# A change to a kernel

A Trainium2 kernel in raw Bass. Each change is traced through the code before it is run; then its result is given, and at the end why.

## The reference

~~~python
import numpy as np
import jax
import jax.numpy as jnp
def _softmax(x, axis=-1):
    return jax.nn.softmax(x, axis=axis)
def _gelu(x):
    return jax.nn.gelu(x, approximate=True)
def _silu(x):
    return jax.nn.silu(x)
def _sigmoid(x):
    return jax.nn.sigmoid(x)
def _layernorm(x, axis=-1, eps=1e-05):
    m = jnp.mean(x, axis=axis, keepdims=True)
    v = jnp.var(x, axis=axis, keepdims=True)
    return (x - m) / jnp.sqrt(v + eps)
def _scatter_add(tgt, idx, src, axis=0):
    return tgt.at[idx].add(src)
def _segment_sum(src, seg, n):
    return jax.ops.segment_sum(src, seg, n)
kernel_name = 'mk_adj_preln_d1_adj_r2_48ab88'
def setup_inputs(seed: int=0):
    np.random.seed(seed)
    _w = jnp.asarray
    def _rec_inputs():
        import jax
        import jax.numpy as jnp
        _gk = jax.random.key(seed)
        x = -0.0005207 + 1.001 * jax.random.normal(jax.random.fold_in(_gk, 1), (8192, 128), jnp.float32)
        _w = (1.0 + jnp.arange(8192, dtype=jnp.float32)) ** (-0.5)
        _w = _w / _w.mean()
        _pij = jnp.clip(0.00195312 * _w[:, None] * _w[None, :], 0.0, 1.0)
        _a = jax.random.uniform(jax.random.fold_in(_gk, 2), (8192, 8192)) < _pij
        adj = _a.astype(jnp.int32)
        return (x, adj)
    x, adj = _rec_inputs()
    def _L0_gnn_setup():
        import jax, jax.numpy as jnp
        import numpy as np
        ALPHA = 0.2
        NEG_INF = -9000000000000000.0
        key = jax.random.key(seed)
        k1, k2, k3, k4 = jax.random.split(key, 4)
        N, F_in, F_out = (4096, 128, 128)
        x = jax.random.normal(k1, (N, F_in), dtype=jnp.float32)
        adj = jax.random.randint(k2, (N, N), 0, 2, dtype=jnp.int32)
        W = jax.random.normal(k3, (F_in, F_out), dtype=jnp.float32) * (1.0 / np.sqrt(F_in))
        a = jax.random.normal(k4, (2 * F_out, 1), dtype=jnp.float32) * 0.05
        return {'x': x, 'adj': adj, 'W': W, 'a': a}
    _L0_gnn_all = _L0_gnn_setup()
    _L0_gnn_in = {k: v for k, v in _L0_gnn_all.items() if k in ('W', 'a')}
    del _L0_gnn_all
    return {'x': x, 'adj': adj, 'L0_gnn_W': _L0_gnn_in['W'], 'L0_gnn_a': _L0_gnn_in['a']}
def reference(x, adj, L0_gnn_W, L0_gnn_a):
    import jax
    import jax.numpy as jnp
    def _L0_gnn_ref(x, adj, W, a):
        import jax, jax.numpy as jnp
        import numpy as np
        ALPHA = 0.2
        NEG_INF = -9000000000000000.0
        h = x @ W
        F_out = h.shape[1]
        a1 = a[:F_out, 0]
        a2 = a[F_out:, 0]
        s1 = h @ a1
        s2 = h @ a2
        e = jax.nn.leaky_relu(s1[:, None] + s2[None, :], negative_slope=ALPHA)
        scores = jnp.where(adj > 0, e, NEG_INF)
        attention = jax.nn.softmax(scores, axis=1)
        h_prime = attention @ h
        return jax.nn.elu(h_prime)
    h = jnp.maximum(_layernorm(x, axis=-1), 0.0)
    x = x + _L0_gnn_ref(h, adj, L0_gnn_W, L0_gnn_a)
    return x
_drawn_inputs = setup_inputs
def setup_inputs(seed=0):
    import zlib
    import numpy as np
    out = dict(_drawn_inputs(seed))
    spreads = {}
    factors = {}
    for name, (base, spread) in spreads.items():
        noise = np.random.default_rng([zlib.crc32(name.encode()), seed]).standard_normal(out[name].shape)
        drawn = base * np.exp(spread * noise) if base else spread * noise
        out[name] = jnp.asarray(drawn.astype(out[name].dtype))
    for name, factor in factors.items():
        out[name] = (out[name] * factor).astype(out[name].dtype)
    return out
~~~

## The kernel

This version passes the check below. Parts that the changes do not touch are left out, as marked.

~~~python
import concourse.bass as bass
from concourse import mybir
from contextlib import ExitStack
dt = mybir.dt
ALU = mybir.AluOpType
ACT = mybir.ActivationFunctionType
AX = mybir.AxisListType
RMAX = bass.bass_isa.ReduceOp.max
ALPHA = 0.2
EPS = 1e-5
PLUS, MINUS = 0x20, 0x10
NOEDGE = PLUS | MINUS
PLUS4, MINUS4 = PLUS * 0x01010101, MINUS * 0x01010101
MINUS_RESCALE = 4.0
FP16_TOP = 32768.0
def build(nc, x, adj, W, a, out):
    N, F = x.shape
    P = 128
    NB = N // P
    NQ = 4
    QC = N // NQ
    NH = 2
    CC = QC // NH
    NS = 4
    NT = CC // 128
    NK = 4
    NJ = NH * NT * NK
    NI = NB // 2
    CH = 2 * NH
# ... lines 30 to 37 stand in the diff
    with ctx:
        def sb(name, shape, d):
            return ctx.enter_context(nc.sbuf_tensor(name, shape, d))
        def bank(name):
            return ctx.enter_context(nc.psum_tensor(name, [P, 512], f32))
        def sem(name):
            return ctx.enter_context(nc.semaphore(name))
        raw = sb("raw", [P, CH * NS * CC], dt.int32)
        noedge = sb("noedge", [P, NH, NS * CC], dt.uint8)
        code = sb("code", [P, NH, NS * CC], dt.int8)
        minus = sb("minus", [P, NH, NS * CW], u32)
        plus = sb("plus", [P, NH, NS * CW], u32)
        uv = sb("uv", [P, NJ, 4 * R], f16)
        s2row = sb("s2row", [P, QC], f32)
# ... lines 52 to 56 left out
        mean_h = sb("mean_h", [P, F], f32)
        scaled_plus = sb("scaled_plus", [P, 2, 2 * R], f32)
        both = sb("both", [P, 2, 2 * R], f32)
        sums = sb("sums", [P, 2, R], f32)
        empty = sb("empty", [P, 2], f32)
        den = sb("den", [P, 2], f32)
        rden = sb("rden", [P, 2], f32)
        rscale = sb("rscale", [P, 2], f32)
        ident = sb("ident", [P, P], f32)
        sel = sb("sel", [P, NS, NQ, 32], f32)
        ones = sb("ones", [P, P], f32)
        w_sb = sb("w_sb", [P, F], f32)
# ... lines 69 to 107 stand in the diff
        ones_ready = sem("ones_ready")
        weights_step = sem("weights_step")
        pe_weights = sem("pe_weights")
        bound_root = sem("bound_root")
        stats_step = sem("stats_step")
        var_ready = sem("var_ready")
# ... lines 114 to 122 stand in the diff
        s2_copied = sem("s2_copied")
        s2_step = sem("s2_step")
        s2max_ready = sem("s2max_ready")
        bexp_ready = sem("bexp_ready")
# ... lines 127 to 134 stand in the diff
        noedge_dve = sem("noedge_dve")
        noedge_act = sem("noedge_act")
# ... lines 137 to 139 left out
        masks_ready = sem("masks_ready")
        chunk_summed = sem("chunk_summed")
# ... lines 142 to 149 left out
        result_stored = sem("result_stored")
        FINISH_STEPS = 10
# ... lines 152 to 175 stand in the diff
                for q in range(CH):
                    sp.wait_ge(noedge_dve, CH * n + q - CH + 1)
                    sp.wait_ge(noedge_act, CH * n + q - CH + 1)
                    load_adj(sp, n, q, (0, 1))
            load_iteration(1)
            with sp.Fori(2, NI) as n:
                load_iteration(n)
                sp.wait_ge(result_ready, n - 1)
                sp.dma_start(out_tiles[:, bass.ds(2 * n - 4, 2), :], result[:, :, :])\
                    .then_inc(result_stored, 16)
                sp.dma_start(xres[:, :, :], x_tiles[:, bass.ds(2 * n - 2, 2), :]).then_inc(xres_landed, 16)
            sp.wait_ge(result_ready, NI - 1)
            sp.dma_start(out_tiles[:, NB - 4:NB - 2, :], result[:, :, :]).then_inc(result_stored, 16)
            sp.dma_start(xres[:, :, :], x_tiles[:, NB - 2:NB, :]).then_inc(xres_landed, 16)
            sp.wait_ge(result_ready, NI)
            sp.dma_start(out_tiles[:, NB - 2:NB, :], result[:, :, :]).then_inc(result_stored, 16)
            sp.wait_ge(result_stored, 16 * NI)
        @block.gpsimd
        def _(pool):
            pool.memset(ident[:, :], 0.0).then_inc(ident_ready, 1)
            pool.wait_ge(ident_ready, 1)
            pool.affine_select(out=ident[:, :], in_=ident[:, :], compare_op=ALU.not_equal, fill=1.0,
                               base=0, pattern=[[-1, P]], channel_multiplier=1).then_inc(ident_ready, 1)
            pool.wait_ge(ident_ready, 2)
# ... lines 200 to 232 stand in the diff
                    load_adj(act, *load, (2, 3))
# ... lines 234 to 251 stand in the diff
            def fetch_factors(pair):
                act.activation(a_now[:, :], a_plus[:, bass.ds(2 * pair, 2)], ACT.Copy)\
                    .then_inc(pair_factors, 1)
# ... lines 255 to 314 stand in the diff
                chunk(n, 0, load=(n, 2))
                fetch_factors(n - 1)
                scale_plus(n - 1, 0)
# ... lines 318 to 325 left out
            act.wait_ge(plus_scaled, NB - 2)
# ... lines 327 to 331 left out
        def _(dve):
            dve.memset(ones[:, :], 1.0).then_inc(ones_ready, 1)
# ... lines 334 to 349 stand in the diff
                step[0] += 1
# ... lines 351 to 360 stand in the diff
                dve.tensor_tensor(ln[:, 3, part], mean_e, mean_o, ALU.add)
                dve.tensor_tensor(ln[:, 4, part], mean_e, mean_o, ALU.subtract)
                after(dve.tensor_tensor(ln[:, 5, part], m2_e, m2_o, ALU.add))
                dve.tensor_scalar(ln[:, 0, part], ln[:, 3, part], 0.5, None, ALU.mult)
                dve.tensor_scalar(ln[:, 5, part], ln[:, 5, part], 1.0 / F, EPS, ALU.mult, ALU.add)
# ... lines 366 to 456 stand in the diff
                dve.scalar_tensor_tensor(both[:, par, :], acc_minus[par][:, 0:2 * R], a_minus[:, bass.ds(b, 1)],
                                         scaled_plus[:, par, :], ALU.mult, ALU.add).then_inc(both_added, 1)
                dve.wait_ge(both_added, b + 1)
                dve.tensor_tensor(sums[:, par, :], both[:, par, 0:R], both[:, par, R:2 * R],
                                  ALU.add).then_inc(sums_ready, 1)
            def finish(pair):
                base = FINISH_STEPS * pair
                dve.wait_ge(sums_ready, 2 * pair + 2)
                dve.tensor_scalar(empty[:, :], sums[:, :, F], 0.0, None, ALU.is_equal).then_inc(finish_step, 1)
                dve.scalar_tensor_tensor(den[:, :], sums[:, :, F], 0.0, sums[:, :, F],
                                         ALU.is_equal, ALU.add).then_inc(finish_step, 1)
# ... lines 468 to 470 left out
                dve.tensor_scalar(rscale[:, :], rden[:, :], h_bound[:, :], None, ALU.mult).then_inc(finish_step, 1)
                dve.wait_ge(finish_step, base + 4)
                for par in range(2):
                    dve.tensor_scalar(fallback[:, par, :], mean_h[:, :], empty[:, par:par + 1], None,
                                      ALU.mult).then_inc(finish_step, 1)
                dve.wait_ge(finish_step, base + 6)
                for par in range(2):
                    ins = dve.scalar_tensor_tensor(y[:, par, :], sums[:, par, 0:F], rscale[:, par:par + 1],
                                                   fallback[:, par, :], ALU.mult, ALU.add)
                ins.then_inc(finish_step, 1)
                dve.wait_ge(finish_step, base + 7)
                dve.tensor_scalar(ymin[:, :, :], y[:, :, :], 0.0, None, ALU.min).then_inc(finish_step, 1)
            def finish_elu(pair):
                base = FINISH_STEPS * pair
                dve.wait_ge(elu_exp, pair + 1)
                dve.tensor_scalar(yexp[:, :, :], yexp[:, :, :], -1.0, None, ALU.add).then_inc(finish_step, 1)
                dve.wait_ge(finish_step, base + 9)
                dve.scalar_tensor_tensor(elu1[:, :, :], y[:, :, :], 0.0, yexp[:, :, :],
                                         ALU.max, ALU.add).then_inc(finish_step, 1)
                dve.wait_ge(finish_step, base + 10)
                dve.wait_ge(xres_landed, 16 * pair + 16)
            def put_result(pair, first=False):
                if not first:
                    dve.wait_ge(result_stored, 16 * pair)
                dve.tensor_tensor(result[:, :, :], elu1[:, :, :], xres[:, :, :], ALU.add)\
                    .then_inc(result_ready, 1)
            def scaled_factors(groups):
                for gr in groups:
                    dve.wait_ge(h_mm, gr + 1)
                    if gr >= 2:
                        dve.wait_ge(low_ready, 2 * gr - 2)
                    h4 = work[gr % 4][:, :].rearrange("p (k f) -> p k f", k=NK)
                    for w in range(2):
# ... lines 504 to 523 stand in the diff
                finish_elu(n - 1)
                put_result(n - 1, first=first)
                add_minus(2 * n, 0)
# ... lines 527 to 533 left out
        @block.tensor
        def _(pe):
# ... lines 536 to 613 stand in the diff
                        pe.wait_ge(both_added, 2 * n + q // NH - 1)
                    chunk(n, q)
# ... lines 616 to 631 left out
~~~

## The check

Each version is built for the chip and then run in the instruction-level simulator with its race detector on. The run must end, and the outputs must be finite and agree with the reference within bounds. A version can fail by a data race, a semaphore race, a deadlock, NaN or inf, wrong values, a read of memory that it has not written, or a refusal by the build. The simulator fills memory that was never written with NaN and refuses most reads of bytes that still belong to an earlier tile.

## Change 1, to the kernel above

~~~diff
--- before.py
+++ after.py
@@ -30,8 +30,11 @@
     R = F + 1
     CW = CC // 4
     G = NJ // NK
+    XP = 4
+    GP = G // XP
     f32, f16, u32 = dt.float32, dt.float16, dt.uint32
     x_tiles = x.rearrange("(b p) f -> p b f", p=P)
+    x_quarters = x.rearrange("(g m p) f -> g p m f", g=NQ, p=P)
     out_tiles = out.rearrange("(b p) f -> p b f", p=P)
     adj_view = adj.rearrange("(b s a) (g h c) -> g h a b s c", s=NS, a=32, g=NQ, h=NH)
     ctx = ExitStack()
@@ -69,39 +72,45 @@
         w_t = sb("w_t", [P, F], f32)
         w_sq = sb("w_sq", [P, F], f32)
         a_sb = sb("a_sb", [P, 2], f32)
-        wa = sb("wa", [P, 2], f32)
         wa2_rep = sb("wa2_rep", [P, 32], f32)
         stats = sb("stats", [P, NB, 6], f32)
         ln = sb("ln", [P, 8, NB], f32)
-        colsum = sb("colsum", [P, 16], f32)
+        colsum = sb("colsum", [P, G], f32)
         colmean = sb("colmean", [P, 1], f32)
         colmean_rep = sb("colmean_rep", [P, P], f32)
         s1col = sb("s1col", [P, NB], f32)
-        small = sb("small", [P, 8], f32)
+        small = sb("small", [P, 12], f32)
+        wa1_row = sb("wa1_row", [P, F], f32)
+        a1_rep = sb("a1_rep", [P, P], f32)
+        s1_terms = sb("s1_terms", [P, NQ, F], f32)
+        hn_t_high = sb("hn_t_high", [P, G // 2, NK * P], f32)
         bexp = sb("bexp", [P, 2, NJ], f32)
         bscaled = sb("bscaled", [P, 2, NJ], f32)
         zmax = sb("zmax", [P, 3, NB], f32)
-        hn = sb("hn", [P, 2, 4, F], f32)
-        hn_set = sb("hn_set", [P, 4, 4 * P], f32)
-        uv32 = sb("uv32", [P, 2, 2, 4, F], f32)
+        hn = sb("hn", [P, 4, NQ, F], f32)
         slot_words = NS * CC
         raw_slot = [raw[:, q * slot_words:(q + 1) * slot_words].rearrange("p (s c) -> p s c", s=NS)
                     for q in range(CH)]
-        x_sb = uv[:, :, :].rearrange("p j c -> p (j c)")[:, 0:2 * NB * F].bitcast(f32)\
-            .rearrange("p (b f) -> p b f", f=F)
-        hn_t = raw[:, 2 * slot_words:2 * slot_words + N].bitcast(f32)
+        uv_flat = uv[:, :, :].rearrange("p j c -> p (j c)")
+        x_sb = uv_flat[:, 0:2 * NB * F].bitcast(f32).rearrange("p (m g f) -> p m g f", g=NQ, f=F)
+        low_start = 3 * NJ // 4 * 4 * R
+        hn_t_low = uv_flat[:, low_start:low_start + N].bitcast(f32).rearrange("p (m n) -> p m n", n=NK * P)
+        hn_t = [hn_t_low[:, m, :] for m in range(G // 2)] + [hn_t_high[:, m, :] for m in range(G // 2)]
+        uv32 = hn[:, :, :, :].rearrange("p (i w) k f -> p i w k f", w=2)
+        fallback, y, ymin, yexp, elu1, xres, result = [
+            hn[:, i // 2, 2 * (i % 2):2 * (i % 2) + 2, :] for i in range(7)]
         s2_turned = plus[:, :, :].rearrange("p h c -> p (h c)").bitcast(f32)\
             .rearrange("p (j a) -> p j a", a=32)
-        fallback, y, ymin, yexp, elu1, xres, result = [
-            uv32[:, i // 4, i // 2 % 2, 2 * (i % 2):2 * (i % 2) + 2, :] for i in range(7)]
         noedge_words = [noedge[:, h, :].bitcast(u32) for h in range(NH)]
         code_words = [code[:, h, :].bitcast(u32) for h in range(NH)]
         acc_plus = [bank(f"acc_plus{i}") for i in range(2)]
         acc_minus = [bank(f"acc_minus{i}") for i in range(2)]
         work = [bank(f"work{i}") for i in range(4)]
-        s1_ps, s1b_ps, mean_ps = acc_plus[0], acc_plus[1], acc_minus[0]
-        misc_ps = work[2]
-        x_landed = [sem(f"x_landed{i}") for i in range(4)]
+        s2_ps = acc_plus
+        s1b_ps = acc_minus[0][:, 0:NS * NB]
+        mean_ps = acc_minus[0][:, NS * NB:NS * NB + F]
+        misc_ps = acc_minus[1]
+        x_landed = [sem(f"x_landed{i}") for i in range(XP)]
         w_landed = sem("w_landed")
         adj_landed = [sem(f"adj_landed{q}") for q in range(CH)]
         ident_ready = sem("ident_ready")
@@ -114,9 +123,9 @@
         root_ready = sem("root_ready")
         hn_ready = sem("hn_ready")
         turned = sem("turned")
-        relu_done = sem("relu_done")
-        s1_mm = sem("s1_mm")
-        s1_copied = sem("s1_copied")
+        evac_dve = sem("evac_dve")
+        evac_act = sem("evac_act")
+        s1_step = sem("s1_step")
         s1b_mm = sem("s1b_mm")
         s1bias_ready = sem("s1bias_ready")
         s2_mm = sem("s2_mm")
@@ -127,8 +136,11 @@
         aexp_ready = sem("aexp_ready")
         mean_step = sem("mean_step")
         mean_mm = sem("mean_mm")
+        rstd_ready = sem("rstd_ready")
+        s2_part = sem("s2_part")
+        bscaled_ready = sem("bscaled_ready")
+        den_ready = sem("den_ready")
         h_mm = sem("h_mm")
-        set_ready = sem("set_ready")
         uv32_ready = sem("uv32_ready")
         high_ready = sem("high_ready")
         low_ready = sem("low_ready")
@@ -152,24 +164,31 @@
         S_ACT = 1
         S_DVE = NS - S_ACT
         block = ctx.enter_context(nc.Block())
+        def parity(n, q):
+            return q % 2 if isinstance(n, int) and n == 0 else q // NH
+        def half(n, q):
+            return q // 2 if isinstance(n, int) and n == 0 else q % NH
         def load_adj(eng, n, q, quarters):
-            b = 2 * n + q // NH
             for g in quarters:
                 eng.dma_start(raw_slot[q][32 * g:32 * g + 32, :, :],
-                              adj_view[g, q % NH, :, b, :, :]).then_inc(adj_landed[q], 16)
+                              adj_view[g, half(n, q), :, 2 * n + parity(n, q), :, :]).then_inc(adj_landed[q], 16)
+        def load_x(eng, i, quarters):
+            for g in quarters:
+                eng.dma_start(x_sb[:, GP * i:GP * (i + 1), g, :], x_quarters[g, :, GP * i:GP * (i + 1), :])\
+                    .then_inc(x_landed[i], 16)
+        def by_set(group):
+            return group.rearrange("f (k g b) -> f k g b", k=NK, g=NQ)
+        def by_node(bank_):
+            return bank_[:, :].rearrange("f (g b k) -> f k g b", g=NQ, k=NK)
         @block.sync
         def _(sp):
             sp.dma_start(w_sb[:, :], W).then_inc(w_landed, 16)
             for i in range(2):
                 sp.dma_start(a_sb[:, i:i + 1], a[i * F:(i + 1) * F, :]).then_inc(w_landed, 16)
-            for i in range(4):
-                part = slice(i * NB // 4, (i + 1) * NB // 4)
-                sp.dma_start(x_sb[:, part, :], x_tiles[:, part, :]).then_inc(x_landed[i], 16)
-            load_adj(sp, 0, 0, (0, 1))
-            load_adj(sp, 0, 1, (0, 1))
-            sp.wait_ge(set_ready, G)
-            load_adj(sp, 0, 2, (0, 1))
-            load_adj(sp, 0, 3, (0, 1))
+            for i in range(XP):
+                load_x(sp, i, (0, 1))
+            for q in range(CH):
+                load_adj(sp, 0, q, (0, 1))
             sp.wait_ge(low_ready, 2 * G)
             sp.dma_start(xres[:, :, :], x_tiles[:, 0:2, :]).then_inc(xres_landed, 16)
             def load_iteration(n):
@@ -200,33 +219,29 @@
             for s in range(NS):
                 for g in range(NQ):
                     pool.tensor_copy(sel[:, s, g, :], ident[:, 32 * s:32 * s + 32]).then_inc(ident_ready, 1)
-            def low_parts(gr):
-                pool.wait_ge(high_ready, 2 * gr + 2)
+            s1_by_group = s1col[:, :].rearrange("p (g m) -> p m g", g=NQ)
+            pool.wait_ge(weights_step, 6)
+            for gr in range(G):
+                pool.wait_ge(hn_ready, gr + 1)
+                if gr:
+                    pool.wait_ge(s1_step, 2 * gr)
+                row = wa1_row[:, :].rearrange("p (o f) -> p o f", o=1).to_broadcast([P, NQ, F])
+                pool.tensor_tensor(s1_terms[:, :, :], hn[:, gr % 4, :, :], row, ALU.mult).then_inc(s1_step, 1)
+                pool.wait_ge(s1_step, 2 * gr + 1)
+                pool.tensor_reduce(s1_by_group[:, gr, :], s1_terms[:, :, :], AX.X, ALU.add).then_inc(s1_step, 1)
+            pool.wait_ge(s2_step, 1)
+            pool.partition_all_reduce(small[:, 1:2], small[:, 0:1], P, RMAX).then_inc(s2max_ready, 1)
+            for gr in range(G):
                 for w in range(2):
+                    pool.wait_ge(high_ready, 2 * gr + w + 1)
                     lo = uv[:, NK * gr:NK * gr + NK, 2 * R * w + R:2 * R * w + R + F]
                     hi = uv[:, NK * gr:NK * gr + NK, 2 * R * w:2 * R * w + F]
                     pool.tensor_tensor(lo, uv32[:, gr % 2, w, :, :], hi, ALU.subtract).then_inc(low_ready, 1)
-            by_set = hn_t.rearrange("f (g m b k) -> f m k g b", g=NQ, b=32, k=NK)
-            pool.wait_ge(relu_done, 16)
-            for gr in range(G):
-                if gr >= 4:
-                    pool.wait_ge(h_mm, gr - 3)
-                for k in range(NK):
-                    ins = pool.tensor_copy(hn_set[:, gr % 4, P * k:P * (k + 1)].rearrange("f (g b) -> f g b", g=NQ),
-                                           by_set[:, gr, k, :, :])
-                ins.then_inc(set_ready, 1)
-                if gr == 3:
-                    pool.wait_ge(s2_step, 1)
-                    pool.partition_all_reduce(small[:, 1:2], small[:, 0:1], P, RMAX).then_inc(s2max_ready, 1)
-                if gr >= 4:
-                    low_parts(gr - 4)
-            for gr in range(G - 4, G):
-                low_parts(gr)
         @block.scalar
         def _(act):
             def chunk(n, q, load=None, first=False):
                 c = CH * n + q
-                h = q % NH
+                h, slot = half(n, q), q % 2
                 if load is not None:
                     act.wait_ge(noedge_dve, c - 1)
                     act.wait_ge(noedge_act, c - 1)
@@ -234,18 +249,19 @@
                 act.wait_ge(adj_landed[q], 64 * n + 64)
                 if not first:
                     act.wait_ge(code_turned, c - 1)
-                act.activation(noedge[:, h, S_DVE * CC:].bitcast(dt.int8),
+                act.activation(noedge[:, slot, S_DVE * CC:].bitcast(dt.int8),
                                raw_slot[q][:, S_DVE:, :].rearrange("p s c -> p (s c)"),
                                ACT.Sign, scale=2.0, bias=small[:, 7:8]).then_inc(noedge_act, 1)
                 for s in range(NS):
-                    ins = act.activation(code[:, h, s * CC:(s + 1) * CC], s2row[:, h * CC:(h + 1) * CC],
+                    ins = act.activation(code[:, slot, s * CC:(s + 1) * CC], s2row[:, h * CC:(h + 1) * CC],
                                          ACT.Sign, bias=s1bias_at(n, q, s))
                 ins.then_inc(signs_ready, 1)
             def s1bias_at(n, q, s):
-                b = 2 * n + q // NH
+                b = 2 * n + parity(n, q)
                 return s1bias[:, bass.ds(b, 1), s:s + 1].rearrange("p b s -> p (b s)")
             def scale_plus(pair, par):
-                act.wait_ge(chunk_summed, CH * pair + NH * par + NH)
+                first = isinstance(pair, int) and pair == 0
+                act.wait_ge(chunk_summed, CH * pair + (3 + par if first else NH * par + NH))
                 act.wait_ge(pair_factors, pair + 1)
                 act.activation(scaled_plus[:, par, :], acc_plus[par][:, 0:2 * R], ACT.Copy,
                                scale=a_now[:, par:par + 1]).then_inc(plus_scaled, 1)
@@ -255,60 +271,74 @@
             def elu_exponential(pair):
                 act.wait_ge(finish_step, FINISH_STEPS * pair + 8)
                 act.activation(yexp[:, :, :], ymin[:, :, :], ACT.Exp).then_inc(elu_exp, 1)
-            load_adj(act, 0, 0, (2, 3))
-            load_adj(act, 0, 1, (2, 3))
-            act.wait_ge(weights_step, 4)
+            for i in range(XP):
+                load_x(act, i, (2, 3))
+            for q in range(CH):
+                load_adj(act, 0, q, (2, 3))
+            act.wait_ge(weights_step, 5)
             act.activation(small[:, 3:4], small[:, 2:3], ACT.Sqrt, scale=float(F)).then_inc(bound_root, 1)
             def root(i):
-                part = slice(i * NB // 4, (i + 1) * NB // 4)
+                part = slice(i * NB // XP, (i + 1) * NB // XP)
                 act.wait_ge(var_ready, i + 1)
                 act.activation(ln[:, 2, part], ln[:, 1, part], ACT.Sqrt).then_inc(root_ready, 1)
-            def relu(i):
-                for gr in range(4 * i, 4 * i + 4):
-                    act.wait_ge(turned, gr + 1)
-                    act.activation(hn_t[:, 4 * P * gr:4 * P * (gr + 1)], work[gr % 2][:, :], ACT.Relu,
-                                   accum_out=colsum[:, gr:gr + 1]).then_inc(relu_done, 1)
+            def normalise(gr):
+                act.wait_ge(rstd_ready, gr // GP + 1)
+                if gr >= 4:
+                    act.wait_ge(turned, gr - 3)
+                    act.wait_ge(s1_step, 2 * gr - 6)
+                for g in range(NQ):
+                    b = NQ * gr + g
+                    ins = act.activation(hn[:, gr % 4, g, :], x_sb[:, gr, g, :], ACT.Relu,
+                                         scale=ln[:, 7, b:b + 1], bias=ln[:, 3, b:b + 1])
+                ins.then_inc(hn_ready, 1)
+            def evacuate(gr):
+                act.wait_ge(turned, gr + 1)
+                act.activation(by_set(hn_t[gr]), by_node(work[gr % 4]), ACT.Copy,
+                               accum_out=colsum[:, gr:gr + 1]).then_inc(evac_act, 1)
+            def s2_rows(i):
+                act.wait_ge(s2_mm, i + 1)
+                act.activation(s2row[:, 512 * i:512 * (i + 1)].rearrange("p (m b k) -> p m k b", k=NK, b=32),
+                               s2_ps[i % 2][:, :].rearrange("p (m k b) -> p m k b", k=NK, b=32),
+                               ACT.Copy).then_inc(s2_copied, 1)
             root(0)
-            root(1)
-            relu(0)
-            root(2)
-            relu(1)
-            root(3)
-            relu(2)
-            relu(3)
+            for gr in range(G):
+                normalise(gr)
+                if gr % GP == GP - 2 and gr // GP + 1 < XP:
+                    root(gr // GP + 1)
+                if gr >= 2 and gr % 2:
+                    evacuate(gr - 2)
+            evacuate(G - 1)
             for i in range(4):
-                act.wait_ge(s2_mm, i + 1)
-                act.activation(s2row[:, 512 * i:512 * (i + 1)], work[i % 2][:, :], ACT.Copy).then_inc(s2_copied, 1)
-            act.wait_ge(s2_step, 4)
+                s2_rows(i)
+            act.wait_ge(s2_step, 3)
             act.activation(bexp[:, 0, :], s2_turned[:, :, 0], ACT.Exp, bias=small[:, 4:5]).then_inc(bexp_ready, 1)
             act.activation(bexp[:, 1, :], s2_turned[:, :, 0], ACT.Exp, bias=small[:, 5:6],
                            scale=ALPHA).then_inc(bexp_ready, 1)
             act.wait_ge(s1bias_ready, 2)
-            chunk(0, 0, first=True)
             def high_parts(groups):
                 for gr in groups:
                     for w in range(2):
                         act.wait_ge(uv32_ready, 2 * gr + w + 1)
                         act.activation(uv[:, NK * gr:NK * gr + NK, 2 * R * w:2 * R * w + F],
                                        uv32[:, gr % 2, w, :, :], ACT.Copy).then_inc(high_ready, 1)
-            high_parts(range(0, G // 2))
+            high_parts(range(0, 2))
+            chunk(0, 0, first=True)
+            high_parts(range(2, 4))
             chunk(0, 1, first=True)
-            high_parts(range(G // 2, G))
-            act.wait_ge(set_ready, G)
-            load_adj(act, 0, 2, (2, 3))
-            load_adj(act, 0, 3, (2, 3))
-            act.wait_ge(s2_step, 7)
+            high_parts(range(4, 8))
+            act.wait_ge(s2_step, 6)
             act.activation(a_plus[:, :], zmax[:, 1, :], ACT.Exp).then_inc(aexp_ready, 1)
             act.activation(a_minus[:, :], zmax[:, 2, :], ACT.Exp).then_inc(aexp_ready, 1)
-            act.wait_ge(aexp_ready, 2)
             chunk(0, 2, load=(1, 0))
+            high_parts(range(8, 11))
             chunk(0, 3, load=(1, 1))
+            high_parts(range(11, G))
             chunk(1, 0, load=(1, 2))
+            chunk(1, 1, load=(1, 3))
             fetch_factors(0)
             scale_plus(0, 0)
-            chunk(1, 1, load=(1, 3))
+            scale_plus(0, 1)
             chunk(1, 2, load=(2, 0))
-            scale_plus(0, 1)
             chunk(1, 3, load=(2, 1))
             elu_exponential(0)
             def iteration(n, last=False):
@@ -334,16 +364,18 @@
             dve.memset(small[:, 7:8], -1.0).then_inc(s1bias_ready, 1)
             dve.wait_ge(w_landed, 48)
             dve.tensor_tensor(w_sq[:, :], w_sb[:, :], w_sb[:, :], ALU.mult).then_inc(weights_step, 1)
+            dve.wait_ge(ones_ready, 1)
+            dve.tensor_scalar(a1_rep[:, :], ones[:, :], a_sb[:, 0:1], None, ALU.mult).then_inc(weights_step, 1)
             dve.wait_ge(pe_weights, 1)
             dve.tensor_copy(w_t[:, :], misc_ps[:, 0:F]).then_inc(weights_step, 1)
-            dve.wait_ge(pe_weights, 3)
-            dve.tensor_copy(wa[:, :], misc_ps[:, 128:130]).then_inc(weights_step, 1)
+            dve.wait_ge(pe_weights, 4)
+            dve.tensor_scalar(wa2_rep[:, :], ones[:, 0:32], misc_ps[:, 128:129], None, ALU.mult)\
+                .then_inc(weights_step, 1)
             dve.reduce_max(small[:, 2:3], misc_ps[:, 256:256 + F], AX.X).then_inc(weights_step, 1)
-            dve.wait_ge(weights_step, 4)
-            dve.tensor_scalar(wa2_rep[:, :], ones[:, 0:32], wa[:, 1:2], None, ALU.mult).then_inc(weights_step, 1)
+            dve.tensor_copy(wa1_row[:, :], misc_ps[:, 384:384 + F]).then_inc(weights_step, 1)
             dve.wait_ge(bound_root, 1)
             dve.tensor_scalar(h_bound[:, :], small[:, 3:4], 1e-30, None, ALU.max).then_inc(weights_step, 1)
-            dve.wait_ge(weights_step, 6)
+            dve.wait_ge(weights_step, 7)
             dve.reciprocal(small[:, 6:7], h_bound[:, :]).then_inc(weights_step, 1)
             step = [0]
             def after(ins):
@@ -351,10 +383,10 @@
                 ins.then_inc(stats_step, 1)
                 dve.wait_ge(stats_step, step[0])
             def variances(i):
-                part = slice(i * NB // 4, (i + 1) * NB // 4)
-                dve.wait_ge(x_landed[i], 16)
-                for b in range(i * NB // 4, (i + 1) * NB // 4):
-                    ins = dve.bn_stats(stats[:, b, :], x_sb[:, b, :])
+                part = slice(i * NB // XP, (i + 1) * NB // XP)
+                dve.wait_ge(x_landed[i], 16 * NQ)
+                for b in range(i * NB // XP, (i + 1) * NB // XP):
+                    ins = dve.bn_stats(stats[:, b, :], x_sb[:, b // NQ, b % NQ, :])
                 after(ins)
                 mean_e, m2_e = stats[:, part, 1], stats[:, part, 2]
                 mean_o, m2_o = stats[:, part, 4], stats[:, part, 5]
@@ -366,91 +398,96 @@
                 after(dve.tensor_tensor(ln[:, 6, part], ln[:, 4, part], ln[:, 4, part], ALU.mult))
                 dve.scalar_tensor_tensor(ln[:, 1, part], ln[:, 6, part], 0.25, ln[:, 5, part],
                                          ALU.mult, ALU.add).then_inc(var_ready, 1)
-            def normalise(i):
-                part = slice(i * NB // 4, (i + 1) * NB // 4)
+            def inverse_roots(i):
+                part = slice(i * NB // XP, (i + 1) * NB // XP)
                 dve.wait_ge(root_ready, i + 1)
                 after(dve.reciprocal(ln[:, 3, part], ln[:, 2, part]))
                 after(dve.tensor_tensor(ln[:, 4, part], ln[:, 3, part], ln[:, 3, part], ALU.mult))
                 after(dve.tensor_tensor(ln[:, 5, part], ln[:, 4, part], ln[:, 1, part], ALU.mult))
                 after(dve.tensor_scalar(ln[:, 6, part], ln[:, 5, part], -0.5, 1.5, ALU.mult, ALU.add))
                 after(dve.tensor_tensor(ln[:, 7, part], ln[:, 6, part], ln[:, 3, part], ALU.mult))
-                for gr in range(4 * i, 4 * i + 4):
-                    if gr >= 2:
-                        dve.wait_ge(turned, gr - 1)
-                    for k in range(4):
-                        b = 4 * gr + k
-                        ins = dve.tensor_scalar(hn[:, gr % 2, k, :], x_sb[:, b, :], ln[:, 0, b:b + 1],
-                                                ln[:, 7, b:b + 1], ALU.subtract, ALU.mult)
-                    ins.then_inc(hn_ready, 1)
+                dve.scalar_tensor_tensor(ln[:, 3, part], ln[:, 0, part], -1.0, ln[:, 7, part],
+                                         ALU.mult, ALU.mult).then_inc(rstd_ready, 1)
+            def evacuate(groups):
+                for gr in groups:
+                    dve.wait_ge(turned, gr + 1)
+                    dve.tensor_scalar(by_set(hn_t[gr]), by_node(work[gr % 4]), 0.0, None, ALU.max, ALU.add,
+                                      accum_out=colsum[:, gr:gr + 1]).then_inc(evac_dve, 1)
             variances(0)
+            inverse_roots(0)
             variances(1)
-            normalise(0)
+            evacuate((0, 2))
+            inverse_roots(1)
             variances(2)
-            normalise(1)
+            evacuate((4, 6))
+            inverse_roots(2)
             variances(3)
-            normalise(2)
-            normalise(3)
-            dve.wait_ge(relu_done, 16)
-            dve.reduce_sum(colmean[:, :], colsum[:, :], AX.X).then_inc(mean_step, 1)
-            dve.wait_ge(mean_step, 1)
-            dve.tensor_scalar(colmean_rep[:, :], ones[:, :], colmean[:, :], 1.0 / N,
-                              ALU.mult, ALU.mult).then_inc(mean_step, 1)
-            dve.wait_ge(s1_mm, 1)
-            dve.tensor_copy(s1col[:, :], s1_ps[:, 0:NB]).then_inc(s1_copied, 1)
-            dve.wait_ge(s2_copied, 4)
-            dve.reduce_max(small[:, 0:1], s2row[:, :], AX.X).then_inc(s2_step, 1)
+            inverse_roots(3)
+            evacuate((8, 10, 12, 14))
+            for i in range(4):
+                dve.wait_ge(s2_copied, i + 1)
+                part = s2row[:, 512 * i:512 * (i + 1)]
+                dve.reduce_max(small[:, 8 + i:9 + i], part, AX.X).then_inc(s2_part, 1)
+                dve.transpose(s2_turned[:, 16 * i:16 * (i + 1), :].rearrange("p (t k) a -> p t k a", k=NK),
+                              part.rearrange("p (t b k) -> p t k b", b=32, k=NK)).then_inc(s2_part, 1)
+            dve.wait_ge(s2_part, 8)
+            dve.reduce_max(small[:, 0:1], small[:, 8:12], AX.X).then_inc(s2_step, 1)
             dve.wait_ge(s1b_mm, 1)
             dve.tensor_copy(s1bias[:, :, :].rearrange("p b s -> p s b"),
-                            s1b_ps[:, 0:NS * NB].rearrange("p (s b) -> p s b", s=NS)).then_inc(s1bias_ready, 1)
-            dve.transpose(s2_turned[:, :, :].rearrange("p (t k) a -> p t k a", k=NK),
-                          s2row[:, :].rearrange("p (t b k) -> p t k b", b=32, k=NK)).then_inc(s2_step, 1)
+                            s1b_ps.rearrange("p (s b) -> p s b", s=NS)).then_inc(s1bias_ready, 1)
             dve.wait_ge(s2max_ready, 1)
             dve.tensor_scalar(small[:, 4:5], small[:, 1:2], -1.0, None, ALU.mult).then_inc(s2_step, 1)
             dve.tensor_scalar(small[:, 5:6], small[:, 1:2], -ALPHA, None, ALU.mult).then_inc(s2_step, 1)
-            dve.wait_ge(s1_copied, 1)
             dve.tensor_scalar(zmax[:, 0, :], s1col[:, :], small[:, 1:2], None, ALU.add).then_inc(s2_step, 1)
-            dve.wait_ge(s2_step, 5)
-            dve.tensor_scalar(zmax[:, 1, :], zmax[:, 0, :], 1.0 - ALPHA, 0.0, ALU.mult, ALU.min)\
-                .then_inc(s2_step, 1)
-            dve.tensor_scalar(zmax[:, 2, :], zmax[:, 0, :], ALPHA - 1.0, 0.0, ALU.mult, ALU.min)\
-                .then_inc(s2_step, 1)
-            dve.wait_ge(mean_mm, 1)
-            dve.tensor_copy(mean_h[:, :], mean_ps[:, 0:F]).then_inc(mean_step, 1)
             dve.wait_ge(bexp_ready, 2)
-            dve.wait_ge(weights_step, 7)
+            dve.wait_ge(weights_step, 8)
             for w in range(2):
                 dve.tensor_scalar(bscaled[:, w, :], bexp[:, w, :], small[:, 6:7], FP16_TOP,
-                                  ALU.mult, ALU.mult).then_inc(bexp_ready, 1)
-                dve.tensor_scalar(uv[:, :, 2 * R * w + F], bexp[:, w, :], FP16_TOP, None,
-                                  ALU.mult).then_inc(bexp_ready, 1)
-            dve.wait_ge(bexp_ready, 6)
-            for w in range(2):
-                dve.scalar_tensor_tensor(uv[:, :, 2 * R * w + R + F], bexp[:, w, :], FP16_TOP,
-                                         uv[:, :, 2 * R * w + F], ALU.mult, ALU.subtract).then_inc(bexp_ready, 1)
+                                  ALU.mult, ALU.mult).then_inc(bscaled_ready, 1)
+            dve.wait_ge(bscaled_ready, 2)
+            def denominators(h):
+                sets = slice(NJ // NH * h, NJ // NH * (h + 1))
+                for w in range(2):
+                    dve.tensor_scalar(uv[:, sets, 2 * R * w + F], bexp[:, w, sets], FP16_TOP, None,
+                                      ALU.mult).then_inc(den_ready, 1)
+                dve.wait_ge(den_ready, 4 * h + 2)
+                for w in range(2):
+                    dve.scalar_tensor_tensor(uv[:, sets, 2 * R * w + R + F], bexp[:, w, sets], FP16_TOP,
+                                             uv[:, sets, 2 * R * w + F], ALU.mult, ALU.subtract)\
+                        .then_inc(den_ready, 1)
+            def constants():
+                dve.tensor_scalar(zmax[:, 1, :], zmax[:, 0, :], 1.0 - ALPHA, 0.0, ALU.mult, ALU.min)\
+                    .then_inc(s2_step, 1)
+                dve.tensor_scalar(zmax[:, 2, :], zmax[:, 0, :], ALPHA - 1.0, 0.0, ALU.mult, ALU.min)\
+                    .then_inc(s2_step, 1)
+                dve.reduce_sum(colmean[:, :], colsum[:, :], AX.X).then_inc(mean_step, 1)
+                dve.wait_ge(mean_step, 1)
+                dve.tensor_scalar(colmean_rep[:, :], ones[:, :], colmean[:, :], 1.0 / N,
+                                  ALU.mult, ALU.mult).then_inc(mean_step, 1)
             def chunk(n, q, first=False):
                 c = CH * n + q
-                h = q % NH
+                slot = q % 2
                 dve.wait_ge(adj_landed[q], 64 * n + 64)
                 if not first:
                     dve.wait_ge(code_ready, c - 1)
-                dve.tensor_scalar(noedge[:, h, 0:S_DVE * CC],
+                dve.tensor_scalar(noedge[:, slot, 0:S_DVE * CC],
                                   raw_slot[q][:, 0:S_DVE, :].rearrange("p s c -> p (s c)"),
                                   0.0, float(NOEDGE), ALU.is_le, ALU.mult).then_inc(noedge_dve, 1)
                 dve.wait_ge(noedge_dve, c + 1)
                 dve.wait_ge(noedge_act, c + 1)
                 dve.wait_ge(signs_ready, c + 1)
-                dve.scalar_tensor_tensor(code_words[h], code_words[h], MINUS4, noedge_words[h],
+                dve.scalar_tensor_tensor(code_words[slot], code_words[slot], MINUS4, noedge_words[slot],
                                          ALU.bitwise_xor, ALU.bitwise_or).then_inc(code_ready, 1)
                 dve.wait_ge(code_ready, c + 1)
                 if not first:
                     dve.wait_ge(chunk_summed, c - 1)
-                dve.transpose(minus[:, h, :].rearrange("p (t s a) -> p s t a", s=NS, a=32),
-                              code_words[h].rearrange("p (s t b) -> p s t b", s=NS, b=32))\
+                dve.transpose(minus[:, slot, :].rearrange("p (t s a) -> p s t a", s=NS, a=32),
+                              code_words[slot].rearrange("p (s t b) -> p s t b", s=NS, b=32))\
                     .then_inc(code_turned, 1)
                 dve.wait_ge(code_turned, c + 1)
-                dve.tensor_scalar(plus[:, h, :], minus[:, h, :], PLUS4, PLUS4,
+                dve.tensor_scalar(plus[:, slot, :], minus[:, slot, :], PLUS4, PLUS4,
                                   ALU.bitwise_and, ALU.bitwise_xor).then_inc(masks_ready, 1)
-                dve.tensor_scalar(minus[:, h, :], minus[:, h, :], MINUS4, MINUS4,
+                dve.tensor_scalar(minus[:, slot, :], minus[:, slot, :], MINUS4, MINUS4,
                                   ALU.bitwise_and, ALU.bitwise_xor).then_inc(masks_ready, 1)
             def add_minus(b, par):
                 dve.wait_ge(plus_scaled, b + 1)
@@ -504,20 +541,32 @@
                         factor = bscaled[:, w, NK * gr:NK * gr + NK].rearrange("p (k o) -> p k o", o=1)\
                             .to_broadcast([P, NK, F])
                         dve.tensor_tensor(uv32[:, gr % 2, w, :, :], h4, factor, ALU.mult).then_inc(uv32_ready, 1)
+            scaled_factors(range(0, 2))
+            denominators(0)
+            constants()
             chunk(0, 0, first=True)
-            scaled_factors(range(0, G // 2))
+            scaled_factors(range(2, 4))
+            dve.wait_ge(mean_mm, 1)
+            dve.tensor_copy(mean_h[:, :], mean_ps).then_inc(mean_step, 1)
             chunk(0, 1, first=True)
-            scaled_factors(range(G // 2, G))
+            scaled_factors(range(4, 8))
+            dve.wait_ge(h_mm, G // 2)
+            denominators(1)
+            scaled_factors(range(8, 10))
+            chunk(0, 2)
+            scaled_factors(range(10, 12))
+            chunk(0, 3)
+            scaled_factors(range(12, G))
             dve.wait_ge(aexp_ready, 2)
             dve.tensor_scalar(a_minus[:, :], a_minus[:, :], MINUS_RESCALE, None, ALU.mult).then_inc(aexp_ready, 1)
-            chunk(0, 2)
-            chunk(0, 3)
             dve.wait_ge(aexp_ready, 3)
             add_minus(0, 0)
+            add_minus(1, 1)
             def iteration(n, first=False):
                 chunk(n, 0)
                 chunk(n, 1)
-                add_minus(2 * n - 1, 1)
+                if not first:
+                    add_minus(2 * n - 1, 1)
                 finish(n - 1)
                 chunk(n, 2)
                 chunk(n, 3)
@@ -536,78 +585,89 @@
             pe.wait_ge(w_landed, 48)
             pe.wait_ge(ident_ready, 2)
             pe.transpose(misc_ps[:, 0:F], w_sb[:, :], ident[:, :]).then_inc(pe_weights, 1)
-            pe.wait_ge(ones_ready, 1)
-            pe.wait_ge(weights_step, 2)
+            pe.wait_ge(weights_step, 3)
             pe.matmul(misc_ps[:, 256:256 + F], ones[:, :], w_sq[:, :], start=True, stop=True)\
                 .then_inc(pe_weights, 1)
-            pe.matmul(misc_ps[:, 128:130], w_t[:, :], a_sb[:, :], start=True, stop=True).then_inc(pe_weights, 1)
-            def s1_columns(gr):
-                pe.wait_ge(relu_done, gr + 1)
-                for b in range(4 * gr, 4 * gr + 4):
-                    ins = pe.matmul(s1_ps[:, b:b + 1], hn_t[:, P * b:P * (b + 1)], wa[:, 0:1],
-                                    start=True, stop=True)
-                return ins
-            for gr in range(16):
-                pe.wait_ge(hn_ready, gr + 1)
-                if gr >= 2:
-                    pe.wait_ge(relu_done, gr - 1)
-                for k in range(4):
-                    ins = pe.transpose(work[gr % 2][:, P * k:P * (k + 1)], hn[:, gr % 2, k, :], ident[:, :])
-                ins.then_inc(turned, 1)
-                if gr == 0:
-                    pe.wait_ge(weights_step, 5)
-                else:
-                    s1_columns(gr - 1)
-            s1_columns(15).then_inc(s1_mm, 1)
-            for i in range(4):
+            pe.matmul(misc_ps[:, 128:129], w_t[:, :], a_sb[:, 1:2], start=True, stop=True).then_inc(pe_weights, 1)
+            pe.matmul(misc_ps[:, 384:384 + F], a1_rep[:, :], w_t[:, :], start=True, stop=True)\
+                .then_inc(pe_weights, 1)
+            def evacuated(upto):
+                if upto >= 1:
+                    pe.wait_ge(evac_dve, (upto + 1) // 2)
+                if upto >= 2:
+                    pe.wait_ge(evac_act, upto // 2)
+            def s2_along(i):
+                evacuated(4 * i + 4)
                 if i >= 2:
                     pe.wait_ge(s2_copied, i - 1)
+                part = hn_t_low if i < 2 else hn_t_high[:, :, :]
+                view = part.rearrange("f m (k g b) -> f g (m k) b", k=NK, g=NQ)
+                first = 4 * NK * (i % 2)
                 for g in range(NQ):
-                    ins = pe.matmul(work[i % 2][32 * g:32 * g + 32, :], wa2_rep[:, :],
-                                    hn_t[:, QC * g + 512 * i:QC * g + 512 * (i + 1)], start=True, stop=True)
+                    ins = pe.matmul(s2_ps[i % 2][32 * g:32 * g + 32, :], wa2_rep[:, :],
+                                    view[:, g, first:first + 4 * NK, :], start=True, stop=True)
                 ins.then_inc(s2_mm, 1)
-            pe.wait_ge(s1_copied, 1)
+            def h_group(gr):
+                if gr >= 4:
+                    pe.wait_ge(uv32_ready, 2 * gr - 6)
+                for k in range(NK):
+                    ins = pe.matmul(work[gr % 4][:, P * k:P * (k + 1)], hn_t[gr][:, P * k:P * (k + 1)],
+                                    w_sb[:, :], start=True, stop=True)
+                ins.then_inc(h_mm, 1)
+            for gr in range(G):
+                pe.wait_ge(hn_ready, gr + 1)
+                evacuated(gr - 3)
+                for k in range(NQ):
+                    ins = pe.transpose(work[gr % 4][:, P * k:P * (k + 1)], hn[:, gr % 4, k, :], ident[:, :])
+                ins.then_inc(turned, 1)
+                if gr == 2:
+                    pe.wait_ge(weights_step, 4)
+                if gr % GP == 2 and gr >= GP:
+                    s2_along(gr // GP - 1)
+            s2_along(3)
+            pe.wait_ge(s1_step, 2 * G)
             pe.wait_ge(ident_ready, 2 + NS * NQ)
             for s in range(NS):
                 ins = pe.matmul(s1b_ps[:, NB * s:NB * (s + 1)], sel[:, s, :, :].rearrange("p g b -> p (g b)"),
                                 s1col[:, :], start=True, stop=True)
             ins.then_inc(s1b_mm, 1)
+            for gr in range(4):
+                h_group(gr)
             pe.wait_ge(mean_step, 2)
-            pe.matmul(mean_ps[:, 0:F], colmean_rep[:, :], w_sb[:, :], start=True, stop=True).then_inc(mean_mm, 1)
-            pe.wait_ge(s2_copied, 4)
-            def h_group(gr):
-                pe.wait_ge(set_ready, gr + 1)
-                if gr >= 4:
-                    pe.wait_ge(uv32_ready, 2 * gr - 6)
+            pe.matmul(mean_ps, colmean_rep[:, :], w_sb[:, :], start=True, stop=True).then_inc(mean_mm, 1)
+            plus8 = [plus[:, i, :].bitcast(dt.float8e4).rearrange("p (t i k) -> p t k i", t=NT, k=NK)
+                     for i in range(2)]
+            minus8 = [minus[:, i, :].bitcast(dt.float8e4).rearrange("p (t i k) -> p t k i", t=NT, k=NK)
+                      for i in range(2)]
+            def products(par, slot, gr):
                 for k in range(NK):
-                    ins = pe.matmul(work[gr % 4][:, P * k:P * (k + 1)], hn_set[:, gr % 4, P * k:P * (k + 1)],
-                                    w_sb[:, :], start=True, stop=True)
-                ins.then_inc(h_mm, 1)
-            for gr in range(G):
-                h_group(gr)
-            plus8 = [plus[:, h, :].bitcast(dt.float8e4).rearrange("p (t i k) -> p t k i", t=NT, k=NK)
-                     for h in range(NH)]
-            minus8 = [minus[:, h, :].bitcast(dt.float8e4).rearrange("p (t i k) -> p t k i", t=NT, k=NK)
-                      for h in range(NH)]
-            def chunk(n, q, first=False):
-                h, par = q % NH, q // NH
+                    j = NK * gr + k
+                    ends = dict(start=(j == 0), stop=(j == NJ - 1))
+                    pe.matmul(acc_plus[par][:, 0:2 * R], plus8[slot][:, gr % NT, k, :], uv[:, j, 0:2 * R], **ends)
+                    ins = pe.matmul(acc_minus[par][:, 0:2 * R], minus8[slot][:, gr % NT, k, :],
+                                    uv[:, j, 2 * R:4 * R], **ends)
+                return ins
+            def chunk(n, q):
                 pe.wait_ge(masks_ready, 2 * CH * n + 2 * q + 2)
                 pe.ldweights(uv[:, 0, 0:P], tile_position=(0, 0))
                 for t in range(NT):
-                    if first:
-                        pe.wait_ge(low_ready, 2 * (NT * h + t) + 2)
-                    for k in range(NK):
-                        j = (NT * h + t) * NK + k
-                        ends = dict(start=(j == 0), stop=(j == NJ - 1))
-                        pe.matmul(acc_plus[par][:, 0:2 * R], plus8[h][:, t, k, :], uv[:, j, 0:2 * R], **ends)
-                        ins = pe.matmul(acc_minus[par][:, 0:2 * R], minus8[h][:, t, k, :],
-                                        uv[:, j, 2 * R:4 * R], **ends)
+                    ins = products(q // NH, q % 2, NT * (q % NH) + t)
                 ins.then_inc(chunk_summed, 1)
-            pe.wait_ge(bexp_ready, 8)
+            pe.wait_ge(s2_copied, 4)
             pe.wait_ge(s1bias_ready, 2)
             pe.wait_ge(mean_step, 3)
-            for q in range(CH):
-                chunk(0, q, first=q < NH)
+            for gr in range(G):
+                pe.wait_ge(low_ready, 2 * gr + 2)
+                if gr % NT == 0:
+                    pe.wait_ge(den_ready, 4 * (gr // NT) + 4)
+                for par in range(2):
+                    if gr % NT == 0:
+                        pe.wait_ge(masks_ready, 4 * (gr // NT) + 2 * par + 2)
+                    ins = products(par, par, gr)
+                    if gr % NT == NT - 1:
+                        ins.then_inc(chunk_summed, 1)
+                if gr + 4 < G:
+                    h_group(gr + 4)
             with pe.Fori(1, NI) as n:
                 for q in range(CH):
                     if q % NH == 0:
~~~

### Trace

1. The diff, hunk by hunk.
 - Constants: `XP`, `GP`, view `x_quarters`.
 - SBUF: `wa`, `hn_set` and separate `uv32` go; `wa1_row`, `a1_rep`, `s1_terms`, `hn_t_high` come; `hn` has 4 slots; `hn_t_low` lies in the tail of `uv`.
 - PSUM: `s2_ps` is `acc_plus`; `s1b_ps` and `mean_ps` share `acc_minus[0]`; `misc_ps` is `acc_minus[1]`.
 - Semaphores: `evac_dve`, `evac_act`, `s1_step`, `rstd_ready`, `s2_part`, `bscaled_ready`, `den_ready` are new; `relu_done`, `set_ready`, `s1_mm`, `s1_copied` go.
 - Loads: x by quarters; all four adjacency chunks at the start; chunk order of n = 0 swapped by `parity` and `half`.
 - Pool: computes s1, then the max, then the low parts.
 - ACT: normalises, evacuates odd groups, copies s2 rows; startup chunks reordered.
 - DVE: evacuates even groups; s2 maxima by part; `denominators`, `constants`; startup reordered.
 - PE: `s2_along` inside the transpose loop; products interleaved with `h_group`.

2. Sizes. G = 16, GP = 4, NJ = 64, R = 129. `low_start` = 48·516 = 24768, plus 8192 gives 32960, within 33024. `x_sb` covers f16 elements 0 to 16383, so the views are disjoint. `hn_t_low` has 8 groups of 512 floats and lies in uv sets 48 to 63.

3. Does SBUF still fit? Removed: 4096 + 8192 + 8192 + 8 bytes. Added: 8192 + 16384 + 2048 + 512 + 512 + 16. Growth is 7176 bytes. The large tensors are `raw` 65536, four of 8192, `uv` 66048 and `s2row` 8192, together 172544. The rest of the printed tensors bring this to about 216900, plus lines 52 to 56, left out. The Trainium skill (SBUF) gives 224 KiB active (229376) and about 208 KiB (212992) once the SWDGE descriptor scratch is reserved. The total is under the first and over the second. No DMA here is issued from gpsimd, and the printed code does not say whether the scratch is reserved, so a refusal by the build stays a risk and is not settled.

4. Setup weights. PE waits `weights_step` 3 (w_sq, a1_rep, w_t) before its three matmuls into `misc_ps`, so the copy of `w_t` out of that bank is over. DVE waits `pe_weights` 4 before its reads at columns 128, 256 and 384. The bank is next written by products, behind `den_ready`, which follows `dve.wait_ge(weights_step, 8)`. Closed.

5. Statistics, first trips. `x_landed[i]` receives four DMAs, 64 = 16·NQ. ACT `root(0)` needs `var_ready` 1; `normalise(0)` needs `rstd_ready` 1, from `inverse_roots(0)`. `root(1)` comes at gr = 2 and needs `variances(1)`, which DVE issues before `evacuate((0, 2))`. That evacuation needs `turned` 3, reached with hn groups 0 to 2, all under `rstd_ready` 1. No cycle here.

6. Bank reuse in the transposes. PE at gr uses `work[gr % 4]` after `evacuated(gr - 3)`. At gr = 8 upto is 5, so `evac_dve` ≥ 3 (groups 0, 2, 4) and `evac_act` ≥ 2 (groups 1, 3). DVE handles 4 and 6 before `inverse_roots(2)`; ACT evacuates 3 at its gr = 5. Satisfied.

7. `s2_along` in the loop: `if gr % GP == 2 and gr >= GP: s2_along(gr // GP - 1)`. The trips are gr = 6 with i = 0, gr = 10 with i = 1, gr = 14 with i = 2. For i = 0, `evacuated(4)` needs 2 and 2: groups 0, 2 and 1, 3, all met. For i = 1, `evacuated(8)` needs 4 and 4: groups 0 to 7; ACT evacuates group 7 in its trip gr = 9. Met.

8. The trip i = 2, at gr = 14. `evacuated(12)` needs `evac_dve` 6 (group 10) and `evac_act` 6 (group 11, evacuated in ACT's trip gr = 13). Both can arrive. Then `if i >= 2: pe.wait_ge(s2_copied, i - 1)` makes PE wait for `s2_copied` ≥ 1. Who increments it? Only ACT's `s2_rows`, through `.then_inc(s2_copied, 1)`.

9. Can ACT reach `s2_rows(0)` at that point? After its loop ACT runs `evacuate(G - 1)`, and only then `for i in range(4): s2_rows(i)`. `evacuate(15)` begins with `act.wait_ge(turned, 16)`. `turned` is incremented once per group by PE, and the sixteenth comes from the transposes of gr = 15. PE issues those after `s2_along(2)`, where it is waiting.

10. Is there another way out? `turned` stands at 15 when PE blocks, since the transposes of gr = 14 precede the call. ACT finishes `normalise(15)` (needs `turned` 12 and `s1_step` 24) and `evacuate(13)` (needs `turned` 14), then stops at 16. DVE evacuates 8 to 14 and then waits for `s2_copied` 1. Pool finishes its s1 groups and then waits for `s2_step` 1, which DVE gives only after the maxima. No engine can release another. A wait on the PE queue holds back the instructions behind it; the reorder window the Trainium skill describes for TensorE pulls only LDWEIGHTS ahead, while matmuls keep program order. The cycle is PE at `s2_copied` 1, ACT at `turned` 16.

11. Remaining places, briefly. `uv32` over `hn` is first written after `h_mm` 1, which follows `s1_step` 32 on PE, so Pool's and PE's reads of `hn` are over. `denominators(1)` and the high parts of groups 12 to 15 overwrite `hn_t_low` after `h_mm` 8. The removed `s2_step` 5 wait before `zmax[:, 1, :]` is covered by `bscaled_ready` 2 on later work of the same FIFO engine. For n = 0, `minus` slot 0 is rewritten after `chunk_summed` 1, given at gr = 7. These close.

12. Weighing. The space total is a possible earlier refusal that turns on a reservation not printed. The cycle between PE and ACT at gr = 14 holds on every schedule and needs no assumption. The forecast is that the kernel stops before any product is computed, with PE waiting for an s2 copy that ACT cannot reach until PE transposes group 15.

Verdict before the run: it deadlocks (chance of passing: 3 in 100).

### Result

The version was refused by the build.

~~~text
AssertionError: ran out of SBUF while allocating tensor hn (dt.float32[128, 4, 4, 128]); need 8192B, have 2304B (base=227040, top=229344)
  line 689, in kernel: build(nc, *args)
  line 90, in build: hn = sb("hn", [P, 4, NQ, F], f32)
  line 43, in sb: return ctx.enter_context(nc.sbuf_tensor(name, shape, d))
~~~

## Trying a fix

Step 3 found it: `hn` needs 8192 B and 229344 − 227040 leaves 2304, so 5888 are missing. Unused `uv` before `hn_t_low` can hold groups 8 to 11 if `denominators(1)` waits for `h_mm` 12. The cycle of steps 8 to 10 is also mended.

~~~diff
--- before.py
+++ after.py
@@ -84,5 +84,5 @@
         a1_rep = sb("a1_rep", [P, P], f32)
         s1_terms = sb("s1_terms", [P, NQ, F], f32)
-        hn_t_high = sb("hn_t_high", [P, G // 2, NK * P], f32)
+        hn_t_high = sb("hn_t_high", [P, G // 4, NK * P], f32)
         bexp = sb("bexp", [P, 2, NJ], f32)
         bscaled = sb("bscaled", [P, 2, NJ], f32)
@@ -94,7 +94,7 @@
         uv_flat = uv[:, :, :].rearrange("p j c -> p (j c)")
         x_sb = uv_flat[:, 0:2 * NB * F].bitcast(f32).rearrange("p (m g f) -> p m g f", g=NQ, f=F)
-        low_start = 3 * NJ // 4 * 4 * R
-        hn_t_low = uv_flat[:, low_start:low_start + N].bitcast(f32).rearrange("p (m n) -> p m n", n=NK * P)
-        hn_t = [hn_t_low[:, m, :] for m in range(G // 2)] + [hn_t_high[:, m, :] for m in range(G // 2)]
+        low_start = 3 * NJ // 4 * 4 * R - N // 2
+        hn_t_low = uv_flat[:, low_start:low_start + 3 * N // 2].bitcast(f32).rearrange("p (m n) -> p m n", n=NK * P)
+        hn_t = [hn_t_low[:, m, :] for m in range(3 * G // 4)] + [hn_t_high[:, m, :] for m in range(G // 4)]
         uv32 = hn[:, :, :, :].rearrange("p (i w) k f -> p i w k f", w=2)
         fallback, y, ymin, yexp, elu1, xres, result = [
@@ -308,6 +308,8 @@
                 if gr >= 2 and gr % 2:
                     evacuate(gr - 2)
+                if gr == G - 3:
+                    s2_rows(0)
             evacuate(G - 1)
-            for i in range(4):
+            for i in range(1, 4):
                 s2_rows(i)
             act.wait_ge(s2_step, 3)
@@ -551,5 +553,5 @@
             chunk(0, 1, first=True)
             scaled_factors(range(4, 8))
-            dve.wait_ge(h_mm, G // 2)
+            dve.wait_ge(h_mm, 3 * G // 4)
             denominators(1)
             scaled_factors(range(8, 10))
@@ -601,7 +603,7 @@
                 if i >= 2:
                     pe.wait_ge(s2_copied, i - 1)
-                part = hn_t_low if i < 2 else hn_t_high[:, :, :]
+                part = hn_t_low if i < 3 else hn_t_high[:, :, :]
                 view = part.rearrange("f m (k g b) -> f g (m k) b", k=NK, g=NQ)
-                first = 4 * NK * (i % 2)
+                first = 4 * NK * (i % 3)
                 for g in range(NQ):
                     ins = pe.matmul(s2_ps[i % 2][32 * g:32 * g + 32, :], wa2_rep[:, :],
~~~

Halving `hn_t_high` frees 8192 B, so `hn` fits with 2304 left. The longer `hn_t_low` spans f16 elements 20672 to 32960, clear of `x_sb`. `h_mm` 12 comes at PE's gr = 7, which needs only factor groups 0 to 7, already issued. ACT copies s2 row part 0 in trip 13, after `s2_mm` 1 from PE's gr = 6. Remaining risk: the build never reached the new instructions, so a refusal or race may still be hidden. Chance of passing: 66 in 100.

The patched version was refused by the build.

~~~text
AssertionError: assertion failed: (engine == EngineType::DVE &&
matches!(axis, AxisListType::X | AxisListType::XY | AxisListType::XYZ |
AxisListType::XYZW)) ||
(engine == EngineType::Pool &&
matches!(axis, AxisListType::C | AxisListType::XYZWC))
  line 691, in kernel: build(nc, *args)
  line 212, in build: @block.gpsimd
  line 231, in _: pool.tensor_reduce(s1_by_group[:, gr, :], s1_terms[:, :, :], AX.X, ALU.add).then_inc(s1_step, 1)
~~~

### A second try, on top of the first

The first fault is gone: all SBUF tensors were allocated, and the build, now in the Pool block, meets a second fault that it hid. The assertion lets `tensor_reduce` run on Pool only along axes C or XYZWC; X belongs to DVE. The change moved the s1 sums to Pool and wrote `pool.tensor_reduce(s1_by_group[:, gr, :], s1_terms[:, :, :], AX.X, ALU.add)`. It is the only printed reduce of that kind on Pool. With the products kept in `s1_terms`, a repair must sum 128 of them per node along the free axis. Halving adds with `tensor_tensor` keep the work on Pool, where a DVE reduce would put new waits into the startup order. One product, six halvings and a last add make 8 steps per group, so every `s1_step` wait needs a new count.

~~~diff
--- before.py
+++ after.py
@@ -225,9 +225,15 @@
                 pool.wait_ge(hn_ready, gr + 1)
                 if gr:
-                    pool.wait_ge(s1_step, 2 * gr)
+                    pool.wait_ge(s1_step, 8 * gr)
                 row = wa1_row[:, :].rearrange("p (o f) -> p o f", o=1).to_broadcast([P, NQ, F])
                 pool.tensor_tensor(s1_terms[:, :, :], hn[:, gr % 4, :, :], row, ALU.mult).then_inc(s1_step, 1)
-                pool.wait_ge(s1_step, 2 * gr + 1)
-                pool.tensor_reduce(s1_by_group[:, gr, :], s1_terms[:, :, :], AX.X, ALU.add).then_inc(s1_step, 1)
+                for i in range(1, 7):
+                    width = F >> i
+                    pool.wait_ge(s1_step, 8 * gr + i)
+                    pool.tensor_tensor(s1_terms[:, :, 0:width], s1_terms[:, :, 0:width],
+                                       s1_terms[:, :, width:2 * width], ALU.add).then_inc(s1_step, 1)
+                pool.wait_ge(s1_step, 8 * gr + 7)
+                pool.tensor_tensor(s1_by_group[:, gr, :], s1_terms[:, :, 0], s1_terms[:, :, 1],
+                                   ALU.add).then_inc(s1_step, 1)
             pool.wait_ge(s2_step, 1)
             pool.partition_all_reduce(small[:, 1:2], small[:, 0:1], P, RMAX).then_inc(s2max_ready, 1)
@@ -286,5 +292,5 @@
                 if gr >= 4:
                     act.wait_ge(turned, gr - 3)
-                    act.wait_ge(s1_step, 2 * gr - 6)
+                    act.wait_ge(s1_step, 8 * gr - 24)
                 for g in range(NQ):
                     b = NQ * gr + g
@@ -628,5 +634,5 @@
                     s2_along(gr // GP - 1)
             s2_along(3)
-            pe.wait_ge(s1_step, 2 * G)
+            pe.wait_ge(s1_step, 8 * G)
             pe.wait_ge(ident_ready, 2 + NS * NQ)
             for s in range(NS):
~~~

Widths 64 down to 2 and a last add into `s1_by_group` give the same sums, each step behind the one before. ACT reuses an `hn` slot after `8 * gr - 24`, the end of group gr − 4, and PE waits for 128; no wait gains a new dependence on another engine. Open risks are the instructions not yet built, above all the DVE `tensor_scalar` with `accum_out` and the views in `s2_along`, and races that only the run shows. Chance of passing: 62 in 100.

The patched version passed the check.

The pass confirms that the tensors fit, that the halving adds give correct sums, and that no wait deadlocks; the patched version was not run on a chip. Both refusals are cured. The cycle hunk was not tested alone. Given up: `denominators(1)` now waits for `h_mm` 12 instead of 8, and one Pool reduce per group becomes seven ordered adds. The first forecast's "needs only factor groups 0 to 7" leaves out `low_ready` 16 and `masks_ready` 4.

## Why change 1 failed

The deciding rule is the usable space of about 208 KiB per partition that the Trainium skill (SBUF) gives; the refusal itself comes from the message. What kept the kernel under it before was that its tensors took 7176 bytes less. The allocator stood 18332 bytes above the printed tensors, likely the 16384-byte scratch plus tensors not printed and rounding.

The second refusal, which the first hid, rests on a rule of the build stated in its message: which axes each engine may reduce. Before the change PE formed s1 by matmuls into `s1_ps`, so Pool had no free-axis sum to make.

The trace in hindsight. Step 3 added the printed tensors rightly, then left the refusal "not settled" because no DMA is issued from gpsimd. It thereby let the reservation depend on use; the cited page subtracts the scratch without such a condition. The printed sum alone exceeded 212992 by 3908 bytes, and the tensors on left-out lines only add to it.

Step 12 then ranked a fault of the run above one of the build, though a build refusal is met first. The trace also listed "Pool: computes s1" and never tested whether Pool may reduce along X.

The cycle of steps 8 to 10 follows from the code, but it was not run, since no program existed. The patched version does not have it: `if gr == G - 3:` brings `s2_rows(0)` before `evacuate(G - 1)`, and PE awaits the later parts only in `s2_along(3)`, after the sixteenth `turned`, or behind it.

To carry over. When a change adds large SBUF tensors to a nearly full kernel, compare the byte total with about 208 KiB per partition on trn2, counting the descriptor scratch as taken even if no DMA is issued from gpsimd. Check also that each instruction moved to another engine is allowed there with its axis. Rank either refusal ahead of any deadlock.
